# A change to a kernel

A Trainium2 kernel in raw Bass. Each change is traced through the code before it is run; then its result is given, and at the end why.

## The inputs

From the reference program:

~~~python
kernel_name = 'mk_decoder_preln_d1_seqx_r8_14fb7f'
~~~

The reference program's inputs, by name, type and shape:

~~~text
x: float32 [8, 128, 256]
ctx_2048: float32 [8, 128, 256]
mask_Bx1x2048_fk1: float32 [8, 1, 256]
L0_attn_w_qkv: float32 [768, 256]
L0_attn_w_out: float32 [256, 256]
L0_attn_w_c1: float32 [64, 256]
L0_attn_w_c2: float32 [1, 64]
L0_xattn_Wq: float32 [128, 128]
L0_xattn_bq: float32 [128]
L0_xattn_Wk: float32 [128, 128]
L0_xattn_bk: float32 [128]
L0_xattn_Wv: float32 [128, 128]
L0_xattn_bv: float32 [128]
L0_ffn_expert_bias: float32 [8]
L0_ffn_gate_w: float32 [8, 256]
L0_ffn_w1: float32 [8, 128, 256]
L0_ffn_w2: float32 [8, 256, 128]
L0_ffn_w3: float32 [8, 128, 256]
L0_ffn_sw1: float32 [128, 256]
L0_ffn_sw2: float32 [256, 128]
L0_ffn_sw3: float32 [128, 256]
~~~

## The kernel

This version passes the check below. Parts that the changes do not touch are left out, as marked.

~~~python
from contextlib import ExitStack
import concourse.bass as bass
from concourse import mybir
import numpy as np
F32 = mybir.dt.float32
BF16 = mybir.dt.bfloat16
ALU = mybir.AluOpType
ACT = mybir.ActivationFunctionType
AX = mybir.AxisListType
P = 128
B, D = 8, 256
PAIRS = B // 2
H = 16
HD1, HD2 = D // H, P // H
E = 8
# ... lines 16 to 26 left out
HALF, U = P // 2, H // 2
# ... lines 28 to 31 left out
UP0, UP1, MISC, DOWN = 4, 5, 6, 7
PV, SEL = UP0, UP1
KEY_BANK, VALUE_BANK = 2, 3
BOTH, FIRST, SECOND = slice(0, 2), slice(0, 1), slice(1, 2)
TURN0, TURN1 = PAIRS - 1, PAIRS
def columns(batches):
    return slice(P * batches.start, P * batches.stop)
class Banks:
    def __init__(self, turn, up, logits, gates, down):
# ... lines 41 to 47 stand in the diff
        return Banks(MISC, (MISC, SEL), MISC, DOWN, DOWN)
    return Banks(UP0, (UP0, UP1), UP0, DOWN, DOWN)
PAIR_BANKS = (0, 2, MISC)
SELF_BANKS = (DOWN, MISC)
# ... lines 52 to 58 stand in the diff
def wait(engine, sem, count):
    if count > 0:
        engine.wait_ge(sem, count)
def out_bank(j):
    return MISC if j else 1
def query_bank(c):
    return MISC if c else KEY_BANK
def place_bank(i, a):
    return (0, 2)[a] if i == PAIRS - 1 else SEL
# ... lines 68 to 82 left out
def decoder(nc, x, ctx_in, mask, wqkv, wout, wq, wk, wv, bq, bk, bv, ebias, gate, w13, w2,
            cos, sin, keep_qk, keep_kq, ident, lower, out):
    with ExitStack() as stack:
# ... lines 86 to 89 left out
        ps = stack.enter_context(nc.psum_tensor("ps", [P, 8, 512], F32))
# ... lines 91 to 102 left out
        id_f = sb("id_f", [P, P])
# ... lines 104 to 136 left out
        stack2 = [[sb(f"stack2_{p}{n}", [P, U, 2, D], BF16) for n in "qk"] for p in range(2)]
# ... lines 138 to 155 left out
        gates = sb("gates", [P, 2, E])
        gT = sb("gT", [E, D])
        g_bc = sb("g_bc", [P, E, D])
# ... lines 159 to 245 left out
        exp2 = sem("exp2")
# ... lines 247 to 249 left out
        x2_chain = sem("x2_chain")
# ... lines 251 to 258 left out
        gates_ready = sem("gates_ready")
        g_ps = sem("g_ps")
        gT_sb = sem("gT_sb")
        spread_ps = sem("spread_ps")
        spread_sb = sem("spread_sb")
# ... lines 264 to 266 left out
        u_ready = sem("u_ready")
# ... lines 268 to 274 left out
        def x2_read(turn):
            return 3 * turn + 2
# ... lines 277 to 285 left out
        def _(sp):
# ... lines 287 to 290 left out
            def load_masks(i):
                sp.dma_start(m_bc[:, i % 3], mask[2 * i:2 * i + 2].rearrange("a o t -> o a t").broadcast_to([P, 2, D])
# ... lines 293 to 314 left out
            def cross_mask_rows(i):
                for n in range(2):
                    for s in range(2):
                        rows = d_mrow[n, i, s].rearrange("j d a t -> (j d) (a t)").rearrange("r (o n) -> r o n", o=1)
                        sp.dma_start(stack2[i % 2][n][MASK_SLOTS[s]::STEP2].rearrange("r u a t -> r u (a t)"),
                                     rows.broadcast_to([2 * HD2, U, 2 * D])).then_inc(mask2_ld[i % 2], 16)
            def cross_max(i, a):
                sp.wait_ge(mT2_sb, 2 * i + a + 1)
                for half in range(2):
                    first = HALF * half + MAX_ROW2
                    sp.dma_start(stack2[i % 2][0][first:first + 2 * STEP2 + 1:STEP2, :, a, :],
                                 mT2[HALF * half:HALF * half + 3 * U, a, :]).then_inc(mrow2_ld[a], 16)
# ... lines 327 to 332 left out
            def gates_store(turn, batches=BOTH):
                cols = columns(batches)
                sp.wait_ge(gT_sb, turn + 1)
                sp.dma_start(d_gates[:, cols], gT[:, cols]).then_inc(g_st, 16)
            def gates_load(turn, batches=BOTH):
                cols = columns(batches)
                sp.wait_ge(g_st, 16 * (turn + 1))
                for q in range(E // 2):
                    rows = d_gates[2 * q:2 * q + 2, cols].rearrange("(o e) t -> o e t", o=1)
                    sp.dma_start(g_bc[:, 2 * q:2 * q + 2, cols],
                                 rows.broadcast_to([P, 2, cols.stop - cols.start])).then_inc(g_ld[q], 16)
# ... lines 344 to 351 left out
            def body(i, has_experts, has_self, has_next):
# ... lines 353 to 355 left out
                if has_experts:
                    gates_store(f)
                if has_next:
                    self_part(s, 1)
                if has_experts:
                    gates_load(f)
                if has_next:
                    self_part(s, 2)
                cross_max(i, 0)
# ... lines 365 to 382 left out
                cross_max(i, 1)
# ... lines 384 to 386 left out
            sp.dma_start(id_f[:], ident).then_inc(ld_ident, 16)
# ... lines 388 to 416 left out
            for i in range(1, PAIRS - 2):
                body(i, True, True, True)
            body(PAIRS - 2, True, True, False)
            cross_max(PAIRS - 1, 0)
            gates_store(PAIRS - 2)
# ... lines 422 to 429 stand in the diff
        @block.tensor
        def _(pe):
            def self_turn(j):
                pe.wait_ge(xn1_ready, j + 1)
                wait(pe, rope_read, 2 * min(j, 2))
                wait(pe, o2_sb, 2 * (j - 2))
                for k in range(KT):
                    for a in range(2):
                        mm = pe.transpose(ps[:, UP0, D * k + P * a:D * k + P * (a + 1)],
                                          xn1[:, a, P * k:P * (k + 1)], id_f[:])
                mm.then_inc(xT1_ps, 1)
            def self_project(j, n):
# ... lines 442 to 444 left out
                elif n == 1:
                    pe.wait_ge(v1_ready, j + 1)
                elif j == 1:
                    pe.wait_ge(rope_read, 1)
                elif j == 2:
                    pe.wait_ge(attn_ready, 1)
                else:
                    pe.wait_ge(x2_chain, x2_read(2 * (j - 3) + 1))
# ... lines 453 to 467 left out
            def self_max_scores(j, c):
# ... lines 469 to 473 left out
                elif c == 1:
                    if j == 0:
                        pe.wait_ge(v1_ready, 1)
                    elif j == 1:
# ... lines 478 to 497 left out
            def self_exp_scores(j, c, banks):
# ... lines 499 to 502 left out
                elif c >= len(banks):
# ... lines 504 to 513 left out
            def self_values(j, c):
# ... lines 515 to 520 left out
                for n in range(4):
                    mm = pe.matmul(ps[32 * n:32 * n + 32, DOWN, P * g:P * (g + 1)], v1[:, j % 2, a, 4 * g + n, :],
                                   prob1[:, c % 2, P * n:P * (n + 1)], start=True, stop=True)
                mm.then_inc(values1, 1)
            def self_place(j, a):
# ... lines 526 to 528 left out
                elif j == 0:
                    pe.wait_ge(rope_read, 3)
                elif j + 1 < PAIRS:
                    pe.wait_ge(rope_read, 2 * j + 3)
                else:
                    pe.wait_ge(x2_chain, x2_read(2 * (j - 2) + 1))
                for q in range(2):
                    for parity in range(2):
                        mm = pe.matmul(ps[HALF * parity:HALF * (parity + 1), (SEL, MISC)[a], D * q:D * (q + 1)],
# ... lines 538 to 566 left out
            def cross_max_scores(i, a, u, pair):
# ... lines 568 to 583 left out
                if i == PAIRS - 1:
                    if a == 0 and u == 0:
                        pe.wait_ge(mT2_sb, 2 * i)
                    elif a == 0 and u > 5:
                        pe.wait_ge(exp2, 16 * i + u - 7)
                    else:
                        pe.wait_ge(max2_done, 16 * i + U * a + u)
                elif a == 0 and u < 2:
                    wait(pe, exp2, 16 * i - 1 + u if i else 0)
                elif a == 0 or u < 5:
                    pe.wait_ge(max2_done, 16 * i + U * a + u - 1 + (a and u == 4))
                if a == 1 and u > 4 and i < PAIRS - 1:
                    pe.wait_ge(exp2, 16 * i + u - 4)
# ... lines 597 to 603 left out
            def cross_turn_max(i, a):
                pe.wait_ge(mparts2_ready, 2 * i + a + 1)
                mT = ps[:, turn_bank(i, a), :].bitcast(BF16)
                for t in range(2):
                    mm = pe.transpose(mT[:, P * t:P * (t + 1)], mparts2[:, a, t], id_b[:])
                mm.then_inc(mT2_ps, 1)
            def cross_exp_scores(i, a, u, pair):
                p = i % 2
                if u == 0:
                    pe.wait_ge(mrow2_ld[a], 32 * (i + 1))
                if i == PAIRS - 1:
                    if a == 0 and u == 0:
                        pe.wait_ge(mT2_sb, 2 * i + 1)
                    elif a == 0:
# ... lines 618 to 628 stand in the diff
                    pe.wait_ge(max2_done, 16 * i + 11)
                elif u < 5 and u != 1:
                    pe.wait_ge(max2_done, 16 * i + (13, 14, 16)[u - 2])
                elif u > 4:
                    pe.wait_ge(exp2, 16 * i + u - 1)
                for t in range(2):
                    for half in range(2):
                        rows = slice(HALF * half, HALF * (half + 1))
                        mm = pe.matmul(ps[:, PAIR_BANKS[pair] + half, D * t:D * (t + 1)],
                                       stack2[p][1][rows, u, a, P * t:P * (t + 1)],
                                       stack2[p][0][rows, u, a, :], start=True, stop=True)
                mm.then_inc(scores_b2, 1)
            def cross_values(i, a, g, t):
                if t == 0:
                    pe.wait_ge(exp2, 16 * i + U * a + 2 * g + 2)
                    if g == 0:
                        pe.wait_ge(v2_ready, i + 1)
                        if a == 1:
                            pe.wait_ge(o2_sb, 2 * i + 1)
                        elif i == 0:
                            pe.wait_ge(rope_read, 6)
                        elif i < PAIRS - 1:
                            pe.wait_ge(u_ready, 9 * i)
                        else:
                            pe.wait_ge(o2_sb, 2 * i)
                windows = v2[:, 2 * a + t].rearrange("p h c -> p (h c)")
                for n in range(4):
                    h = 4 * g + n
                    first = 32 * h - HD2 * (g % 2)
                    mm = pe.matmul(ps[32 * n:32 * n + 32, PV, D * (g // 2):D * (g // 2 + 1)],
                                   windows[:, first:first + 32], prob[:, h % 8, D * t:D * (t + 1)],
                                   start=(g % 2 == 0 and t == 0), stop=(g % 2 == 1 and t == 1), skip_group_check=True)
                if t == 1:
                    mm.then_inc(values2, 1)
            def cross_place(i, a):
                pe.wait_ge(o2_sb, 2 * i + a + 1)
                if a == 1 and i < PAIRS - 1:
                    pe.wait_ge(x2_chain, x2_read(2 * i))
                elif a == 1:
                    pe.wait_ge(exp2, 16 * PAIRS)
                elif i == PAIRS - 1:
                    pe.wait_ge(exp2, 16 * i + U)
                elif i == 0:
                    pe.wait_ge(attn_ready, 3)
                else:
                    pe.wait_ge(u_ready, 9 * i)
                for q in range(2):
                    for g in range(2):
                        mm = pe.matmul(ps[HALF * g:HALF * (g + 1), place_bank(i, a), D * q:D * (q + 1)],
                                       own2[:, q], o2[:, g, :], start=True, stop=True)
                mm.then_inc(placed2, 1)
            def experts_turn(i, batches=BOTH):
                bank, rows = banks_of(i, batches), range(batches.start, batches.stop)
                if batches == BOTH:
                    if i + 3 < PAIRS:
                        pe.wait_ge(rope_read, 2 * (i + 4))
                    elif i + 2 < PAIRS:
# ... lines 686 to 688 left out
                elif batches == FIRST:
                    pe.wait_ge(exp2, 16 * (PAIRS - 1) + U)
                else:
                    pe.wait_ge(exp2, 16 * PAIRS)
                pe.wait_ge(xn3_ready, i + 1)
                for k in range(KT):
                    for a in rows:
                        mm = pe.transpose(ps[:, bank.turn, D * k + P * a:D * k + P * (a + 1)],
                                          xn3[:, a, P * k:P * (k + 1)], id_f[:])
                mm.then_inc(xT3_ps, 1)
            def experts_score(i, batches=BOTH):
# ... lines 700 to 708 left out
            def expert_up(i, n, batches=BOTH):
                e, u, cols = ORDER[n], 9 * i + n, columns(batches)
                if n > 1:
                    pe.wait_ge(u_ready, u - 1)
                if u == 0:
                    pe.wait_ge(ld_experts, 16 * 6)
                if n == 0:
                    pe.wait_ge(ez_ready, i + 1)
                    wait(pe, u_ready, 9 * i)
                if n == 1 and batches == BOTH:
                    if i + 2 < PAIRS:
# ... lines 720 to 727 stand in the diff
                    for k in range(KT):
                        mm = pe.matmul(ps[:, banks_of(i, batches).up[n % 2], D * w + cols.start:D * w + cols.stop],
                                       w13_sb[:, e, k, w, :], xn3T[:, k, cols], start=(k == 0), stop=(k == KT - 1))
                mm.then_inc(up, 1)
            def experts_gates(i, batches=BOTH):
                pe.wait_ge(gates_ready, i + 1)
# ... lines 734 to 753 stand in the diff
                    mm = pe.matmul(ps[:, banks_of(i, batches).down, D * a:D * (a + 1)], hT[:, n % 2, P * a:P * (a + 1)],
                                   w2_sb[:, e, :], start=(n == 0 and a == batches.start), stop=(n == E),
                                   skip_group_check=True)
                mm.then_inc(down, 1)
            def body(i, has_experts, has_self, has_next):
                j, s, f = i + 1, i + 2, i - 1
                order = LEAD if i else LATE
                for step in range(9):
                    if step == 0:
                        for u in order[0]:
                            cross_max_scores(i, 0, u, u % 2)
# ... lines 765 to 768 left out
                    if has_experts and step == 0:
                        cross_place(f, 1)
                    if has_self and step > 0:
                        self_values(j, step - 1)
                    if step > 0:
                        for u in order[step]:
                            cross_max_scores(i, 0, u, u % 2)
# ... lines 776 to 789 left out
                if has_experts:
                    expert_up(f, 0)
                    experts_gates(f)
                    expert_up(f, 1)
                for k in range(E + 2):
                    if has_experts and k + 2 <= E:
                        expert_up(f, k + 2)
                    if k == 0:
                        cross_turn_max(i, 0)
# ... lines 799 to 805 left out
                    if 3 < k < 8:
                        cross_max_scores(i, 1, k - 4, k % 2)
                    if has_experts and k > 0:
                        expert_down(f, k - 1)
                for n, (kind, u, pair) in enumerate(JOBS):
                    if (kind, u) == ("exp", 1):
# ... lines 812 to 815 left out
                    if kind == "exp":
                        cross_exp_scores(i, 0, u, pair)
                        if u >= 2:
                            cross_values(i, 0, (u - 2) // 2, u % 2)
                    else:
                        cross_max_scores(i, 1, u, pair)
                    if (kind, u) == ("exp", 5):
                        cross_turn_max(i, 1)
                for t in range(2):
                    cross_values(i, 0, 3, t)
                for u in range(U + 2):
                    if u < U:
                        cross_exp_scores(i, 1, u, u % 2)
                    if has_next and u < 8:
                        self_max_scores(s, u)
                    if u >= 2:
                        cross_values(i, 1, (u - 2) // 2, u % 2)
                    if u == 2:
                        cross_place(i, 0)
                    if has_self and not has_next:
                        for n in EARLY[u]:
                            cross_max_scores(j, 0, n, 2)
# ... lines 838 to 875 left out
            cross_place(last - 1, 1)
            cross_max_scores(last, 0, 6, 0)
            cross_max_scores(last, 0, 7, 1)
            experts_turn(last - 1)
            experts_score(last - 1)
            cross_turn_max(last, 0)
            cross_max_scores(last, 1, 0, 1)
            expert_up(last - 1, 0)
            experts_gates(last - 1)
            expert_up(last - 1, 1)
# ... lines 886 to 917 stand in the diff
                if k == 0:
                    cross_place(last, 1)
                if k > 0:
                    expert_down(TURN0, k - 1, FIRST)
                if k == 4:
                    experts_turn(TURN1, SECOND)
                if k == 5:
                    experts_score(TURN1, SECOND)
# ... lines 926 to 932 stand in the diff
                if k > 0:
                    expert_down(TURN1, k - 1, SECOND)
        @block.scalar
        def _(act):
            def self_tokens(j):
                act.wait_ge(xT1_ps, j + 1)
                wait(act, up, 9 * (j - 3))
                act.copy(xn1T[:].rearrange("p k s -> p (k s)"), ps[:, UP0, :]).then_inc(xT1_sb, 1)
            def self_values_copy(j):
# ... lines 942 to 945 left out
                act.copy(v1[:, j % 2, :, :, 0:HD1], ps[:, UP0 if j else MISC, :].rearrange("p (a h d) -> p a h d", a=2, h=H)
                         ).then_inc(v1_ready, 1)
            def self_high(j):
                act.wait_ge(rope_done, 2 * j + 2)
                wait(act, stack1_ld, N_STACK1 * j)
                act.copy(parts1[:, 0], qk1[:]).then_inc(high1, 1)
            def self_mid(j):
                act.wait_ge(rest1_ready, j + 1)
                act.copy(parts1[:, 1], qk1[:]).then_inc(mid1, 1)
            def self_turn_max(j):
                act.wait_ge(mT1_ps, j + 1)
                act.copy(mT1[:], ps[0:3 * H, MISC, :].bitcast(BF16)[:, 0:D]).then_inc(mT1_sb, 1)
# ... lines 958 to 962 left out
            def self_out(j, a):
                act.wait_ge(values1, 8 * j + 4 * a + 4)
                wait(act, placed1, 2 * (j - 1) + a + 1)
                act.copy(o1[:, :, P * a:P * (a + 1)], ps[:, DOWN, :].rearrange("p (g s) -> p g s", g=4)
                         ).then_inc(o1_sb, 1)
            def turn_max(i, a):
                act.wait_ge(mT2_ps, 2 * i + a + 1)
                wait(act, mrow2_ld[a], 32 * i)
                act.copy(mT2[:, a, :], ps[:, turn_bank(i, a), :].bitcast(BF16)[:, 0:D]).then_inc(mT2_sb, 1)
            def exponential(i, a, u, pair):
                n = U * a + u
                act.wait_ge(scores_b2, 16 * i + n + 1)
                if n % 2 == 0:
                    wait(act, values2, 8 * i + n // 2 - 1)
                bank = PAIR_BANKS[pair]
                act.activation(prob[:, 2 * (u % 4):2 * (u % 4) + 2, :], ps[:, bank:bank + 2, :], ACT.Exp).then_inc(exp2, 1)
            def cross_out(i, a):
                act.wait_ge(values2, 8 * i + 4 * a + 4)
                wait(act, placed2, 2 * i + a)
                act.copy(o2[:].rearrange("p g s -> p (g s)"), ps[:, PV, :]).then_inc(o2_sb, 1)
            def cross_high(c, n):
# ... lines 984 to 988 left out
                act.copy(parts2[:, 0], qk2[:]).then_inc(high2[n], 1)
            def cross_mid(c, n):
                act.wait_ge(rest2_ready[n], c + 1)
                act.copy(parts2[:, 1], qk2[:]).then_inc(mid2[n], 1)
            def experts_tokens(i, batches=BOTH):
                cols = columns(batches)
                act.wait_ge(xT3_ps, i + 1)
                act.copy(xn3T[:, :, cols],
                         ps[:, banks_of(i, batches).turn, :].rearrange("p (k s) -> p k s", k=KT)[:, :, cols]
                         ).then_inc(xT3_sb, 1)
            def experts_logits(i, batches=BOTH):
                act.wait_ge(logits, i + 1)
                act.activation(ez[:, batches, :].rearrange("p a e -> p (a e)"),
                               ps[:, banks_of(i, batches).logits, E * batches.start:E * batches.stop], ACT.Exp, scale=-1.0
                               ).then_inc(ez_ready, 1)
            def tanh_up(i, n, batches=BOTH):
                cols = columns(batches)
# ... lines 1006 to 1011 stand in the diff
                act.copy(gT[:, cols], ps[0:E, banks_of(i, batches).gates, D + cols.start:D + cols.stop]).then_inc(gT_sb, 1)
            def body(i, has_experts, has_self, has_next):
                j, s, f = i + 1, i + 2, i - 1
                if has_experts:
                    cross_out(f, 1)
# ... lines 1017 to 1025 left out
                if has_experts:
                    experts_tokens(f)
# ... lines 1028 to 1031 left out
                if has_experts:
                    experts_logits(f)
                if has_next:
                    self_mid(s)
                if has_experts:
                    experts_gates(f)
                for k in range(E + 1):
                    if has_experts:
                        tanh_up(f, k)
                    if k == 0:
                        turn_max(i, 0)
# ... lines 1043 to 1050 left out
                for kind, u, pair in JOBS:
                    if kind == "exp":
                        exponential(i, 0, u, pair)
                    if (kind, u) == ("exp", 5):
                        turn_max(i, 1)
                cross_out(i, 0)
                for u in range(U):
                    exponential(i, 1, u, u % 2)
# ... lines 1059 to 1072 left out
            act.dma_start(bv_sb[:], bv.broadcast_to([P, P])).then_inc(ld_cross, 16)
# ... lines 1074 to 1076 left out
            act.dma_start(ebias_sb[:], ebias.broadcast_to([P, E])).then_inc(ld_gate, 16)
            act.dma_start(gate_sb[:], gate.rearrange("(k p) n -> p k n", p=P)).then_inc(ld_gate, 16)
            act.dma_start(lower_sb[:].rearrange("p e f -> p (e f)"), lower.broadcast_to([P, E * E])).then_inc(ld_gate, 16)
# ... lines 1080 to 1098 left out
            last = PAIRS - 1
            cross_out(last - 1, 1)
            experts_tokens(last - 1)
            experts_logits(last - 1)
            turn_max(last, 0)
# ... lines 1104 to 1121 stand in the diff
                    cross_out(last, 1)
# ... lines 1123 to 1132 stand in the diff
        def _(pool):
            nc.gpsimd.memset(minus_half[:], -0.5).then_inc(small_fills, 1)
            def inverse_deviation(which, turn):
                pool.wait_ge(var_ready[which], turn + 1)
                nc.gpsimd.tensor_tensor(rstd[:], var_eps[:], minus_half[:], ALU.pow).then_inc(rstd_ready[which], 1)
            def self_sine(j):
                for n in range(2):
                    pool.wait_ge(rope_read, 2 * j + n + 1)
                    part = swapped[:, n, :].rearrange("p (g s) -> p g s", g=4)
                    nc.gpsimd.tensor_tensor(part, part, sin_sb[:].rearrange("p (o s) -> p o s", o=1)
                                            .broadcast_to([P, 4, P]), ALU.mult).then_inc(sin_done, 1)
            def cross_mask_values(c):
                pool.wait_ge(v2t_ready, c + 1)
                wait(pool, values2, 8 * c)
                for n in range(4):
                    keep = m_col[:, c % 3, n // 2, n % 2:n % 2 + 1].rearrange("p (o u) -> p o u", o=1)
                    ins = nc.gpsimd.tensor_tensor(v2[:, n, :, 0:HD2], v2t[:, n, :].rearrange("p (h d) -> p h d", h=H),
                                                  keep.broadcast_to([P, H, HD2]), ALU.mult)
# ... lines 1151 to 1156 left out
            def expert_product(i, n, batches=BOTH):
                u, cols = 9 * i + n, columns(batches)
                pool.wait_ge(u_ready, u + 1)
# ... lines 1160 to 1218 left out
            nc.gpsimd.tensor_copy(own1[:].rearrange("p q (n d) -> p q n d", n=4),
                                  id_f[:].rearrange("p (n q d) -> p q n d", n=4, q=2)).then_inc(owns, 1)
            for q in range(2):
                nc.gpsimd.tensor_copy(own2[:, q].rearrange("p (j n d) -> p j n d", j=2, n=4),
                                      id_f[:].rearrange("p (n q j d) -> p q j n d", n=4, q=2, j=2)[:, q]).then_inc(owns, 1)
# ... lines 1224 to 1237 left out
            body(0, False, True, True)
            for i in range(1, PAIRS - 2):
                body(i, True, True, True)
            body(PAIRS - 2, True, True, False)
            cross_mask_values(PAIRS - 1)
            inverse_deviation(2, PAIRS - 2)
            for n in range(E + 1):
                expert_product(PAIRS - 2, n)
                if n == 7:
                    inverse_deviation(2, TURN0)
            for n in range(E + 1):
                expert_product(TURN0, n, FIRST)
                if n == 3:
                    inverse_deviation(2, TURN1)
            for n in range(E + 1):
                expert_product(TURN1, n, SECOND)
        @block.vector
        def _(dve):
            v = nc.vector
            ln = [Chain(dve, s, 2) for s in (ln1_chain, ln2_chain, ln3_chain)]
            def layer_norm(which, turn, src, xn, ready, batches=BOTH):
# ... lines 1259 to 1275 left out
            def mask_rows():
# ... lines 1277 to 1295 left out
                for c in range(3):
                    src = mrow_q[:, c:c + 1, :]
                    ins = v.tensor_copy(mrow_k[:, 3 + 3 * c:6 + 3 * c, :], src.broadcast_to([B, 3, D]))
# ... lines 1299 to 1315 left out
            def self_rope(j, n):
                dve.wait_ge(proj1, 2 * j + n + 1)
                v.tensor_tensor(qk1[:, n, :].rearrange("p (g s) -> p g s", g=4),
                                ps[:, (UP1, UP0)[n], :].rearrange("p (g s) -> p g s", g=4),
                                cos_sb[:].rearrange("p (o s) -> p o s", o=1).broadcast_to([P, 4, P]), ALU.mult)
                v.stream_shuffle(swapped[:, n, :], ps[:, (UP1, UP0)[n], :], [lane ^ U for lane in range(32)]
# ... lines 1322 to 1337 left out
            def self_normalise(j, a):
                cols = slice(P * a, P * (a + 1))
                own = ps[:, (SEL, MISC)[a], :].rearrange("p (q c s) -> p q c s", q=2, c=KT)
# ... lines 1341 to 1350 left out
            x2c = Chain(dve, x2_chain, 3)
# ... lines 1352 to 1372 left out
            def cross_value_bias(c):
                dve.wait_ge(v2_proj, c + 1)
                wait(dve, v2_ready, c)
                v.tensor_tensor(v2t[:], ps[:, VALUE_BANK, :].rearrange("p (n c) -> p n c", n=4),
                                bv_sb[:].rearrange("p (o c) -> p o c", o=1).broadcast_to([P, 4, P]), ALU.add
                                ).then_inc(v2t_ready, 1)
            def cross_max(i, a, u, pair):
                bank = PAIR_BANKS[pair]
                dve.wait_ge(scores_a2, 16 * i + U * a + u + 1)
                v.tensor_reduce(max2[:, a].rearrange("p t (j u) -> p j t u", j=2)[:, :, :, u],
                                ps[:, bank:bank + 2, :].rearrange("p j (t s) -> p j t s", t=2), AX.X, ALU.max
                                ).then_inc(max2_done, 1)
            def cross_max_parts(i, a):
                dve.wait_ge(max2_done, 16 * i + U * (a + 1))
                if i == 0 and a == 0:
                    dve.wait_ge(fills2, 3)
                parts = mparts2[:, a].rearrange("p t (j r) -> p (t j) r", j=2)
                max_parts(mp2, 2 * i + a, max2[:, a].rearrange("p t (j u) -> p (t j) u", j=2),
                          mrest2[:, a].rearrange("p t (j u) -> p (t j) u", j=2),
                          [parts[:, :, U * c:U * (c + 1)] for c in range(3)], mparts2_ready)
# ... lines 1393 to 1403 left out
            def experts_norm(i, batches=BOTH):
                p = (PAIRS - 1 if batches == SECOND else i) % 3
                dve.wait_ge(x2_ready, 2 * PAIRS if batches == SECOND else 2 * i + batches.stop)
                if batches == BOTH:
                    dve.wait_ge(xT1_ps, min(i + 4, PAIRS))
                layer_norm(2, i, xr[:, p], xn3, xn3_ready, batches)
            def read_up(i, n, batches=BOTH):
                cols = columns(batches)
                dve.wait_ge(up, 9 * i + n + 1)
                wait(dve, th_ready, 9 * i + max(n - 1, 0))
                wait(dve, wu_ready, 9 * i + max(n - 1, 0))
                src = ps[:, banks_of(i, batches).up[n % 2], :].rearrange("p (w t) -> p w t", w=2)[:, :, cols]
# ... lines 1416 to 1423 stand in the diff
                    ins = v.tensor_tensor(u13[:, n % 2, :, cols], src,
                                          gate_row.broadcast_to([P, 2, cols.stop - cols.start]), ALU.mult)
                ins.then_inc(u_ready, 1)
            def hidden(i, n, batches=BOTH):
                cols = columns(batches)
# ... lines 1429 to 1433 left out
            def experts_route(i, batches=BOTH):
                b, nb = batches, batches.stop - batches.start
                dve.wait_ge(ez_ready, i + 1)
                if i == 0:
                    dve.wait_ge(ld_gate, 16 * 3)
                route.start(i)
                route.link(v.tensor_scalar(den[:, b], ez[:, b], 1.0, None, ALU.add))
                route.link(v.reciprocal(score[:, b], den[:, b]))
                route.link(v.tensor_tensor(biased[:, b], score[:, b],
                                           ebias_sb[:].rearrange("p (o e) -> p o e", o=1).broadcast_to([P, nb, E]),
                                           ALU.add))
                other = biased[:, b].rearrange("p a (o f) -> p a o f", o=1).broadcast_to([P, nb, E, E])
                own = biased[:, b].rearrange("p a (e o) -> p a e o", o=1).broadcast_to([P, nb, E, E])
                v.tensor_tensor(above[:, b], other, own, ALU.is_gt)
                route.link(v.tensor_tensor(equal[:, b], other, own, ALU.is_equal))
                route.link(v.tensor_tensor(equal[:, b], equal[:, b],
                                           lower_sb[:].rearrange("p (o e) f -> p o e f", o=1)
                                           .broadcast_to([P, nb, E, E]), ALU.mult))
                route.link(v.tensor_tensor(above[:, b], above[:, b], equal[:, b], ALU.add))
                route.link(v.tensor_reduce(rank[:, b], above[:, b], AX.X, ALU.add))
                v.scalar_tensor_tensor(gates[:, b], rank[:, b], 2.0, score[:, b], ALU.is_lt, ALU.mult
                                       ).then_inc(gates_ready, 1)
                route.end()
            def experts_finish(i, batches=BOTH):
                p = (PAIRS - 1 if batches == SECOND else i) % 3
                dve.wait_ge(down, 9 * (i + 1))
                v.scalar_tensor_tensor(xr[:, p, batches], ps[:, banks_of(i, batches).down, :]
                                       .rearrange("p (a d) -> p a d", a=2)[:, batches], 0.5,
                                       xr[:, p, batches], ALU.mult, ALU.add).then_inc(x3_ready, 1)
            def body(i, has_experts, has_self, has_next):
# ... lines 1464 to 1467 left out
                for u in range(2):
                    cross_max(i, 0, u, u % 2)
                if has_experts:
                    cross_out(f, 1)
                    experts_norm(f)
                for u in range(2, 6):
                    cross_max(i, 0, u, u % 2)
# ... lines 1475 to 1481 left out
                cross_max(i, 0, 6, 0)
                if has_experts:
                    experts_route(f)
                cross_max(i, 0, 7, 1)
                cross_max_parts(i, 0)
                if has_experts:
                    read_up(f, 0)
                if has_self:
                    self_normalise(j, 1)
                for k in range(E + 1):
                    if has_experts and k < E:
                        read_up(f, k + 1)
# ... lines 1494 to 1504 left out
                    if 3 < k < 8:
                        cross_max(i, 1, k - 4, k % 2)
                if has_experts:
                    experts_finish(f)
                for kind, u, pair in JOBS:
                    if kind == "max":
                        cross_max(i, 1, u, pair)
                cross_max_parts(i, 1)
# ... lines 1513 to 1518 left out
                if has_self and not has_next:
                    for u in range(4):
                        cross_max(j, 0, u, 2)
                cross_out(i, 0)
                if has_self and not has_next:
                    for u in range(4, 6):
                        cross_max(j, 0, u, 2)
# ... lines 1526 to 1529 left out
            v.tensor_copy(id_b[:], id_f[:]).then_inc(consts, 1)
            v.tensor_copy(keep_sb[:], keep_f[:].rearrange("p n (o s) -> p n o s", o=1).broadcast_to([P, 2, 4, P])
# ... lines 1532 to 1565 left out
            cross_out(last - 1, 1)
            experts_norm(last - 1)
            for u in (6, 7):
                cross_max(last, 0, u, u - 6)
            cross_max_parts(last, 0)
            experts_route(last - 1)
# ... lines 1572 to 1588 stand in the diff
                for k in range(E + 1):
                    if k < E:
                        read_up(turn, k + 1, batches)
                    hidden(turn, k, batches)
                    if k == 0 and batches == FIRST:
                        cross_out(PAIRS - 1, 1)
                    if k == 2 and batches == FIRST:
                        experts_norm(TURN1, SECOND)
                    if k == 7 and batches == FIRST:
                        experts_route(TURN1, SECOND)
                experts_finish(turn, batches)
def _tables():
# ... lines 1601 to 1603 left out
    cos = np.repeat(np.tile(np.cos(angle), (2, 1)), U, axis=0).astype(np.float32)
    sin = np.repeat(np.tile(np.sin(angle), (2, 1)) * sign, U, axis=0).astype(np.float32)
# ... lines 1606 to 1608 left out
    return cos, sin, keep, np.ascontiguousarray(keep.T), np.eye(P, dtype=np.float32), lower
def kernel(**inputs):
# ... lines 1611 to 1613 left out
    parity, depth, low = np.arange(2)[:, None, None], np.arange(HD1)[None, :, None], np.arange(U)[None, None, :]
# ... lines 1615 to 1617 left out
    half, pair = np.arange(2)[:, None, None], np.arange(U)[None, None, :]
# ... lines 1619 to 1634 left out
    for name, a in arrays.items():
        a = np.ascontiguousarray(a)
        feed[f"in_{name}"] = a
        args.append(nc.dram_tensor(f"in_{name}", a.shape, mybir.dt.from_np(a.dtype), kind="ExternalInput").ap())
    args.append(nc.dram_tensor("out_0", (B, P, D), F32, kind="ExternalOutput").ap())
# ... lines 1640 to 1642 left out
~~~

## The check

Each version is built for the chip and then run in the instruction-level simulator with its race detector on. The run must end, and the outputs must be finite and agree with the reference within bounds. A version can fail by a data race, a semaphore race, a deadlock, NaN or inf, wrong values, a read of memory that it has not written, or a refusal by the build. The simulator fills memory that was never written with NaN and refuses most reads of bytes that still belong to an earlier tile.

## Change 1, to the kernel above

~~~diff
--- before.py
+++ after.py
@@ -41,7 +41,7 @@
         self.turn, self.up, self.logits, self.gates, self.down = turn, up, logits, gates, down
 def banks_of(i, batches):
     if batches == FIRST:
-        return Banks(1, (SEL, 0), 1, 1, 1)
+        return Banks(1, (0, SEL), 1, None, 1)
     if batches == SECOND:
         return Banks(3, (3, MISC), 3, None, PV)
     if i == PAIRS - 2:
@@ -52,7 +52,14 @@
 JOBS = (("exp", 0, 0), ("max", 4, 1), ("exp", 1, 2), ("max", 5, 0), ("exp", 2, 1), ("max", 6, 2), ("exp", 3, 0),
         ("max", 7, 1), ("exp", 4, 1), ("exp", 5, 0), ("exp", 6, 1), ("exp", 7, 0))
 EARLY = ((0,), (1,), (2,), (3,), (), (), (), (4,), (5,), ())
-SPREAD = (DOWN, 2)
+LAST_JOBS = ((("exp", 0), ("max", 1), ("exp", 1), ("max", 2), ("exp", 2), ("max", 3)),
+             (("values", 0), ("exp", 3), ("max", 4)),
+             (("exp", 4), ("values", 1), ("max", 5)),
+             (("exp", 5), ("max", 6)),
+             (("values", 2), ("exp", 6), ("max", 7)),
+             (("exp", 7),), (("values", 3),), (), (), ())
+SPREAD = ((SEL, 1), (DOWN, 2))
+LAST_PAIR = (1, 1, 1, 2, 1, 2, 1, 2)
 LEAD = ((0, 1), (2,), (3,), (), (4,), (5,), (6,), (), (7,))
 LATE = ((), (), (), (0, 1), (), (2, 3), (4,), (5,), (6, 7))
 ORDER = (E,) + tuple(range(E))
@@ -422,8 +429,6 @@
             gates_load(PAIRS - 2)
             cross_max(PAIRS - 1, 1)
             store(PAIRS - 2)
-            gates_store(TURN0, FIRST)
-            gates_load(TURN0, FIRST)
             store_batch(TURN0, 0)
             store_batch(TURN1, 1)
             sp.wait_ge(out_st, 16 * (PAIRS + 1))
@@ -618,11 +623,11 @@
                         pe.wait_ge(exp2, 16 * i + u)
                     elif u == 0:
                         pe.wait_ge(mT2_sb, 2 * i + 2)
-                    elif u == 1:
+                    elif u == 3:
                         pe.wait_ge(x3_ready, i)
                         pe.wait_ge(u_ready, 9 * i)
                     else:
-                        pe.wait_ge(exp2, 16 * i + U + u - 1)
+                        pe.wait_ge(exp2, 16 * i + U + u - (u > 3))
                 elif a == 1:
                     pe.wait_ge(exp2, 16 * i + U + max(u - 1, 0))
                 elif u == 0:
@@ -720,8 +725,10 @@
                         pe.wait_ge(attn_ready, 2 * (i + 2) + 1)
                     else:
                         pe.wait_ge(x2_chain, x2_read(2 * i + 1))
+                if n == 0 and batches == FIRST:
+                    pe.wait_ge(x2_chain, x2_read(2 * TURN0))
                 if n == 1 and batches == FIRST:
-                    pe.wait_ge(x2_chain, x2_read(2 * TURN0))
+                    pe.wait_ge(spread_sb, 1)
                 if n == 1 and batches == SECOND:
                     pe.wait_ge(exp2, 16 * PAIRS)
                 for w in range(2):
@@ -734,20 +741,25 @@
                 for a in range(batches.start, batches.stop):
                     mm = pe.transpose(ps[0:E, banks_of(i, batches).gates, D + P * a:D + P * (a + 1)], gates[:, a, :], id_f[:])
                 mm.then_inc(g_ps, 1)
-            def gates_spread():
-                pe.wait_ge(gates_ready, TURN1 + 1)
-                pe.wait_ge(x2_chain, x2_read(2 * TURN0 + 1))
-                pe.wait_ge(exp2, 16 * PAIRS)
+            def gates_spread(i, a):
+                pe.wait_ge(gates_ready, i + 1)
+                if a == 0:
+                    pe.wait_ge(u_ready, 9 * TURN0)
+                else:
+                    pe.wait_ge(x2_chain, x2_read(2 * TURN0 + 1))
+                    pe.wait_ge(exp2, 16 * PAIRS)
                 for e in range(E):
-                    mm = pe.matmul(ps[:, SPREAD[e // 4], P * (e % 4):P * (e % 4 + 1)],
-                                   gates[:, 1, e:e + 1].broadcast_to([P, P]), id_f[:], start=True, stop=True)
+                    mm = pe.matmul(ps[:, SPREAD[a][e // 4], P * (e % 4):P * (e % 4 + 1)],
+                                   gates[:, a, e:e + 1].broadcast_to([P, P]), id_f[:], start=True, stop=True)
                     if e % 4 == 3:
                         mm.then_inc(spread_ps, 1)
             def expert_down(i, n, batches=BOTH):
                 e = ORDER[n]
                 pe.wait_ge(h_ready, 9 * i + n + 1)
-                if n == 0 and batches != SECOND:
+                if n == 0 and batches == BOTH:
                     pe.wait_ge(gT_sb, i + 1)
+                if n == 0 and batches == FIRST:
+                    pe.wait_ge(spread_sb, 2)
                 if n == 0 and batches == SECOND:
                     pe.wait_ge(o2_sb, 2 * PAIRS)
                 for a in range(batches.start, batches.stop):
@@ -886,32 +898,34 @@
             for k in range(E + 2):
                 if k + 2 <= E:
                     expert_up(last - 1, k + 2)
-                if k < 4:
-                    for u in (2 * k, 2 * k + 1):
+                for kind, u in LAST_JOBS[k]:
+                    if kind == "exp":
                         cross_exp_scores(last, 0, u, 0)
-                if 0 < k < 5:
-                    for t in range(2):
-                        cross_values(last, 0, k - 1, t)
-                if k < 7:
-                    cross_max_scores(last, 1, k + 1, 1)
-                if k == 5:
-                    cross_place(last, 0)
+                    elif kind == "max":
+                        cross_max_scores(last, 1, u, 1)
+                    else:
+                        for t in range(2):
+                            cross_values(last, 0, u, t)
                 if k > 0:
                     expert_down(last - 1, k - 1)
+                if k == 5:
+                    cross_turn_max(last, 1)
                 if k == 7:
+                    cross_place(last, 0)
+                if k > 6:
+                    cross_exp_scores(last, 1, k - 7, LAST_PAIR[k - 7])
+            for u in range(3, U + 2):
+                if u < U:
+                    cross_exp_scores(last, 1, u, LAST_PAIR[u])
+                for n in ((0, 1) if u == 3 else (u - 2,)):
+                    cross_values(last, 1, n // 2, n % 2)
+                if u == 4:
                     experts_turn(TURN0, FIRST)
-                if k == 8:
+                if u == 6:
                     experts_score(TURN0, FIRST)
-                    cross_turn_max(last, 1)
-            for u in range(U + 2):
-                if u < U:
-                    cross_exp_scores(last, 1, u, 2 if u % 2 else 1)
-                if u >= 2:
-                    cross_values(last, 1, (u - 2) // 2, u % 2)
-                if u == 3:
-                    experts_gates(TURN0, FIRST)
-                if u > 7:
-                    expert_up(TURN0, u - 8, FIRST)
+            expert_up(TURN0, 0, FIRST)
+            gates_spread(TURN0, 0)
+            expert_up(TURN0, 1, FIRST)
             for k in range(E + 2):
                 if k + 2 <= E:
                     expert_up(TURN0, k + 2, FIRST)
@@ -926,7 +940,7 @@
             for n in range(2):
                 expert_up(TURN1, n, SECOND)
                 if n == 0:
-                    gates_spread()
+                    gates_spread(TURN1, 1)
             for k in range(E + 2):
                 if k + 2 <= E:
                     expert_up(TURN1, k + 2, SECOND)
@@ -1006,6 +1020,11 @@
                 act.wait_ge(u_ready, 9 * i + n + 1)
                 wait(act, h_ready, 9 * i + max(n - 1, 0))
                 act.activation(tanh_u[:, n % 2, cols], u13[:, n % 2, 0, cols], ACT.Tanh, scale=0.5).then_inc(th_ready, 1)
+            def spread(a):
+                for q in range(2):
+                    act.wait_ge(spread_ps, 2 * a + q + 1)
+                    act.copy(g_bc[:, 4 * q:4 * q + 4, P * a:P * (a + 1)],
+                             ps[:, SPREAD[a][q], :].rearrange("p (e s) -> p e s", e=4)).then_inc(spread_sb, 1)
             def experts_gates(i, batches=BOTH):
                 cols = columns(batches)
                 act.wait_ge(g_ps, i + 1)
@@ -1104,18 +1123,21 @@
             experts_gates(last - 1)
             for k in range(E + 1):
                 tanh_up(last - 1, k)
-                if k < 4:
-                    for u in (2 * k, 2 * k + 1):
+                for kind, u in LAST_JOBS[k]:
+                    if kind == "exp":
                         exponential(last, 0, u, 0)
-                if k == 4:
+                if k == 6:
                     cross_out(last, 0)
-            experts_tokens(TURN0, FIRST)
-            experts_logits(TURN0, FIRST)
-            turn_max(last, 1)
-            for u in range(U):
-                exponential(last, 1, u, 2 if u % 2 else 1)
-                if u == 2:
-                    experts_gates(TURN0, FIRST)
+                    turn_max(last, 1)
+                if k > 6:
+                    exponential(last, 1, k - 7, LAST_PAIR[k - 7])
+            for u in range(2, U):
+                exponential(last, 1, u, LAST_PAIR[u])
+                if u == 4:
+                    experts_tokens(TURN0, FIRST)
+                if u == 6:
+                    experts_logits(TURN0, FIRST)
+            spread(0)
             for n in range(E + 1):
                 tanh_up(TURN0, n, FIRST)
                 if n == 0:
@@ -1123,10 +1145,7 @@
                 if n == 5:
                     experts_tokens(TURN1, SECOND)
                     experts_logits(TURN1, SECOND)
-            for q in range(2):
-                act.wait_ge(spread_ps, q + 1)
-                act.copy(g_bc[:, 4 * q:4 * q + 4, P:2 * P], ps[:, SPREAD[q], :].rearrange("p (e s) -> p e s", e=4)
-                         ).then_inc(spread_sb, 1)
+            spread(1)
             for n in range(E + 1):
                 tanh_up(TURN1, n, SECOND)
         @block.gpsimd
@@ -1416,8 +1435,8 @@
                 if ORDER[n] == E:
                     ins = v.tensor_copy(u13[:, n % 2, :, cols], src)
                 else:
-                    if batches == SECOND:
-                        dve.wait_ge(spread_sb, ORDER[n] // 4 + 1)
+                    if batches != BOTH:
+                        dve.wait_ge(spread_sb, 2 * batches.start + ORDER[n] // 4 + 1)
                     else:
                         dve.wait_ge(g_ld[ORDER[n] // 2], 16 * (i + 1))
                     gate_row = g_bc[:, ORDER[n]:ORDER[n] + 1, cols]
@@ -1572,17 +1591,18 @@
             cross_max(last, 1, 0, 1)
             read_up(last - 1, 0)
             for k in range(E + 1):
-                if k < E:
+                if 0 < k < E:
+                    read_up(last - 1, k + 1)
+                for kind, u in LAST_JOBS[k]:
+                    if kind == "max":
+                        cross_max(last, 1, u, 1)
+                if k == 0:
                     read_up(last - 1, k + 1)
                 hidden(last - 1, k)
-                if k < 7:
-                    cross_max(last, 1, k + 1, 1)
-                if k == 5:
+                if k == 4:
+                    cross_max_parts(last, 1)
+                if k == 7:
                     cross_out(last, 0)
-                if k == 6:
-                    cross_max_parts(last, 1)
-                    experts_norm(TURN0, FIRST)
-            experts_route(TURN0, FIRST)
             experts_finish(last - 1)
             for turn, batches in ((TURN0, FIRST), (TURN1, SECOND)):
                 read_up(turn, 0, batches)
~~~

### Trace

1. Hunks in order.
- `banks_of` FIRST: up becomes (0, SEL), gates becomes None; turn, logits and down stay bank 1.
- New `LAST_JOBS`; `SPREAD` becomes ((SEL, 1), (DOWN, 2)); new `LAST_PAIR`.
- SP: `gates_store/gates_load(TURN0, FIRST)` removed.
- PE `cross_exp_scores`: the waits of the last turn with a=1 change.
- PE `expert_up` FIRST: n=0 waits `x2_chain`, n=1 waits `spread_sb` 1.
- PE `gates_spread(i, a)`; `expert_down` FIRST n=0 waits `spread_sb` 2.
- PE last section: new schedule.
- ACT: `spread(a)`, and a new order of exponentials, `cross_out`, `turn_max`, tokens and logits.
- DVE `read_up`: FIRST now waits `spread_sb`.
- DVE last section: `cross_max` follows `LAST_JOBS`, `cross_max_parts` is at k=4, `cross_out(last, 0)` at k=7; the lines `experts_norm(TURN0, FIRST)` and `experts_route(TURN0, FIRST)` are removed.

2. Constants: PAIRS=4, last=3, TURN0=3, TURN1=4, U=8, E=8, SEL=5, MISC=6, DOWN=7. PAIR_BANKS gives pair 0 banks 0 and 1, pair 1 banks 2 and 3, pair 2 banks 6 and 7.

3. a=0 schedule on PE. At k=0: exp 0, max 1, exp 1, max 2, exp 2, max 3. Every exp uses pair 0, every max pair 1. Max u waits `max2_done` 48+8+u, so max u-1 has left banks 2 and 3. Exp u>0 waits `exp2` 48+u, so exp u-1 has left banks 0 and 1. DVE emits `cross_max` for 1, 2, 3 at k=0, 4 at k=1, 5 at k=2, 6 at k=3, 7 at k=4, matching PE. Is `prob` overwritten before the values are read? `exponential` at n=4 waits `values2` 24+1, and PE issues values 0 at k=1, before exp 4 at k=2. n=6 waits 24+2, and values 1 is at k=2, before exp 6 at k=4. That closes.

4. Could DVE stall at k=0 by taking the maxima before `read_up(last - 1, 1)`? PE issued `expert_up(last-1, 1)` and also `expert_up` 2 earlier; up 2 waits `u_ready` u-1 = 18+2-1 = 19, which `read_up(last-1, 0)` meets. The maxima need only exp and max progress on PE. ACT runs `tanh_up(2, 0)` first, which needs `u_ready` 19, already met. No cycle is visible there.

5. a=1 pairs: u=0, 1, 2 use banks 2 and 3; u=3 banks 6 and 7; u=4 pair 1; u=5 pair 2; u=6 pair 1; u=7 pair 2. u=1 waits 48+8+1, so u=0 has been read. u=2 waits +2, so u=1 has been read. u=4 waits `exp2` 48+8+3, so u=2 has been read; u=5 waits +4, so u=3 has been read. u=3 waits `x3_ready` 3 (bank 7 drained by `experts_finish(2)`) and `u_ready` 27 (bank 6 as up of turn 2 read). u=0 waits `mT2_sb` 8, which follows max parts and therefore max 7. These reuses are ordered.

6. Spread for FIRST: `gates_spread(3, 0)` writes SEL and bank 1 after `u_ready` 27 and `gates_ready` 4. `spread(0)` waits `spread_ps` 1 and 2 and increments `spread_sb` to 2; `spread(1)` waits 3 and 4. `read_up` FIRST waits 0+e//4+1, SECOND 2+e//4+1. The counts agree. `expert_up` n=1 writes SEL only after `spread_sb` 1, and `expert_down` writes bank 1 only after 2.

7. Who now supplies `gates_ready` 4 and the normalised input? PE `experts_turn(TURN0, FIRST)` at u=4 does `pe.wait_ge(xn3_ready, i + 1)`, that is 4. `xn3_ready` is passed only by `experts_norm` to `layer_norm`, one call per turn. The calls are `experts_norm(f)` in the bodies (i=1 and 2, so f=0 and 1), `experts_norm(last - 1)` for turn 2, then `experts_norm(TURN1, SECOND)` inside the final loop. The TURN0 call was the deleted line.

8. Was it moved? The DVE hunk header says 17 old lines and 18 new. The new lines are `cross_max`, `read_up`, the loop head, `if 0 < k < E`, `read_up`, the `LAST_JOBS` loop with its test and `cross_max`, `if k == 0`, `read_up`, `hidden`, the k=4 pair, the k=7 pair, `experts_finish`, the turn loop and `read_up`: 18, with no norm and no route. The line after that is `for k in range(E + 1)` as printed, holding only the SECOND norm and route. The left-out lines are unchanged and served a version in which the deleted call supplied turn 3. The call is gone.

9. First consequence, on Pool. After `expert_product(PAIRS - 2, 7)` it calls `inverse_deviation(2, TURN0)`, which waits `var_ready[2]` for 4. That semaphore gets its count from the DVE `layer_norm(2, ...)`; only turns 0, 1 and 2 have run, so it holds 3. Pool stops before `expert_product(2, 8)`.

10. DVE: `hidden(2, 8)` consumes the product of n=8 (its waits are left out, though `read_up` shows `wu_ready` counted per product). If it waits for that product it stops there, and the later SECOND norm is never reached. If it did not, DVE would go on to `experts_finish(2)` and `read_up(TURN0, 0, FIRST)`, which waits `up` 9*3+1 = 28. PE issues that matmul only after `experts_turn(TURN0, FIRST)`, which needs `xn3_ready` 4. DVE sits at `up` 28 and PE at `xn3_ready` 4. The SECOND norm that could raise it stands later in the DVE queue, at k=2 of the same turn. DVE is a strict FIFO, as the Trainium skill's PSUM page states for vector queues, so no later norm can overtake.

11. Independently, the missing route leaves `gates_ready` at 3, so `gates_spread(3, 0)` would wait for 4 without end as well.

12. Weighing: the bank reuses checked in steps 3 to 6 close by their waits. The lost normalisation stops Pool, PE and DVE on every schedule, before the output of the last pair is stored. The forecast is a deadlock: PE waits for `xn3_ready` 4 while DVE waits, directly or through Pool, for work that can only follow it.

Verdict before the run: it deadlocks (chance of passing: 2 in 100).

### Result

The version deadlocked.

~~~text
DeadlockException: Deadlock detected!
simulate(): machine quiescent with 22 timeline(s) still parked — deadlock:
  Core 0: DVE waits for PL, PL waits for DVE.
  Core 0: DVE is stuck at I-4424 (EventSemaphore, just before kernel.py:1451): wu_ready (Sem220) is 26 and must be >= 27. PL I-3399 (TensorTensor, kernel.py:1180) would add 1, but comes 2 instructions after I-3396, where PL is stuck; 18 more instructions would add to it.
  Core 0: PL is stuck at I-3396 (TensorTensor, kernel.py:1156): var_ready2 (Sem125) is 3 and must be >= 4. DVE I-4474 (TensorScalarPtr, kernel.py:1287) would add 1, but comes 28 instructions after I-4424, where DVE is stuck.
  Core 0: ACT is stuck at I-3080 (EventSemaphore, just before kernel.py:992): scores_b2
~~~

## Trying a fix

Steps 7 to 11 found this: DVE waits for `wu_ready` 27 (at 26), Pool for `var_ready2` 4 (at 3). The norm must follow `cross_out(last, 0)` and precede `hidden(last - 1, 8)`; the route must follow `experts_finish(last - 1)`, whose `x3_ready` 3 frees PE before its `experts_score`.

~~~diff
--- before.py
+++ after.py
@@ -1604,5 +1604,7 @@
                 if k == 7:
                     cross_out(last, 0)
+                    experts_norm(TURN0, FIRST)
             experts_finish(last - 1)
+            experts_route(TURN0, FIRST)
             for turn, batches in ((TURN0, FIRST), (TURN1, SECOND)):
                 read_up(turn, 0, batches)
~~~

At k=7 Pool has already passed product 7, so it can answer the norm's variance and then give product 8. After the finish, PE passes exponential score 3, transposes and scores, and ACT supplies `ez_ready` 4 for the route before `gates_spread`. The counts agree with steps 5 and 6. The remaining risk is a bank or buffer conflict in left-out lines, such as `turn_bank` or `layer_norm`, which the deadlock hid. Chance of passing: 85 in 100.

The patched version passed the check.

The run confirms both insertions together, neither alone; the patched version was not run on a chip. The patch cures the fault and keeps the new schedule; `hidden(last - 1, 8)` and the finish queue behind the norm's wait on Pool, as they did before change 1. The try's "must ... precede" holds only while Pool keeps `if n == 7:`. With `n == E` there, the restored norm could, by the printed lines, also stand after `hidden(last - 1, 8)`. That `cross_out(last, 0)` supplies the `x2_ready` count for the norm was inferred, since its lines are left out.

## Why change 1 failed

A queue runs in order: each side's wait here needs an increment queued behind the other's wait. Change 1 deleted the norm that gave `var_ready[2]` its fourth count, and the next norm, the SECOND one, stands behind `hidden(last - 1, 8)`. Before the change DVE ran the norm at `k == 6`, ahead of its need for product 8, so Pool's `if n == 7:` was safe. A chip would hang too; the Trainium skill's page on debugging hangs lists unsatisfiable semaphore waits as a cause.

The trace in hindsight. Steps 7 to 9 decided it, and they hold. The left-out wait in `hidden` that step 10 left open is settled by the message, which shows DVE waiting for Pool's product.

Step 12 is false in "PE waits for `xn3_ready` 4": `expert_down(last - 1, 8)` at k=9 stands earlier and waits for `h_ready` 27, likely never reached because `hidden` is stuck. That fits ACT waiting on `scores_b2`, likely for u=2 of a=1. Step 10's "PE at `xn3_ready` 4" was only conditional.

The deadlocked run never reached the second fault, the missing route of step 11; the patch restores that call too.

To carry over. When a rescheduling deletes or moves a call on one engine, find the partner call on the other engine and check, in both queues, that the increment it waits for is still issued, and not behind a wait on the partner's own later work.
